# A change to a kernel

A Trainium2 kernel in raw Bass. Each change is traced through the code before it is run; then its result is given, and at the end why.

## The inputs

From the reference program:

~~~python
kernel_name = 'mk_decoder_postln_d4_seqx_r8_a9c818'
~~~

The reference program's inputs, by name, type and shape:

~~~text
x: float32 [16, 64, 128]
ctx_1024: float32 [16, 64, 128]
mask_BxSx1_ff1: float32 [16, 64, 1]
mask_BxS2_bk0: bool [16, 64]
mask_SxS2_bk1: bool [64, 64]
mask_Bx1xSxS2_ik1: int32 [16, 1, 64, 64]
L0_attn_Wq_w: float32 [128, 128]
L0_attn_Wq_b: float32 [128]
L0_attn_Wk_w: float32 [128, 128]
L0_attn_Wk_b: float32 [128]
L0_attn_Wv_w: float32 [128, 128]
L0_attn_Wv_b: float32 [128]
L0_attn_Wo_w: float32 [128, 128]
L0_attn_Wo_b: float32 [128]
L0_attn_Ww_w: float32 [16, 128]
L0_attn_Ww_b: float32 [16]
L0_attn_Wr_w: float32 [16, 128]
L0_attn_Wr_b: float32 [16]
L0_xattn_WQ: float32 [128, 128]
L0_xattn_bQ: float32 [128]
L0_xattn_WK: float32 [128, 128]
L0_xattn_bK: float32 [128]
L0_xattn_WV: float32 [128, 128]
L0_xattn_bV: float32 [128]
L0_xattn_WO: float32 [128, 128]
L0_xattn_bO: float32 [128]
L0_ffn_wqkv: float32 [2, 128, 1536]
L0_ffn_q_scale: float32 [2, 64]
L0_ffn_k_scale: float32 [2, 64]
L0_ffn_wo: float32 [2, 512, 128]
L0_ffn_ln_g: float32 [2, 128]
L0_ffn_ln_b: float32 [2, 128]
L0_ffn_w1: float32 [2, 128, 682]
L0_ffn_b1: float32 [2, 682]
L0_ffn_w2: float32 [2, 341, 128]
L0_ffn_b2: float32 [2, 128]
L1_attn_W_qkv: float32 [384, 128]
L1_xattn_Wq: float32 [128, 128]
L1_xattn_bq: float32 [128]
L1_xattn_Wk: float32 [128, 128]
L1_xattn_bk: float32 [128]
L1_xattn_Wv: float32 [128, 128]
L1_xattn_bv: float32 [128]
L1_xattn_Wo: float32 [128, 128]
L1_xattn_bo: float32 [128]
L1_ffn_scores: float32 [512, 8]
L1_ffn_expert_weights: float32 [512, 2]
L1_ffn_top_experts: int32 [512, 2]
L1_ffn_w1: float32 [128, 1024]
L1_ffn_w2: float32 [1024, 128]
L2_attn_W_in: float32 [128, 128]
L2_attn_b_in: float32 [128]
L2_attn_W_out: float32 [128, 128]
L2_attn_b_out: float32 [128]
L2_attn_decay: float32 []
L2_attn_mix: float32 []
L2_xattn_Wqkv: float32 [128, 384]
L2_xattn_bqkv: float32 [384]
L2_xattn_Wo: float32 [128, 128]
L2_xattn_bo: float32 [128]
L2_ffn_w_router: float32 [16, 128]
L2_ffn_gate_up_proj: float32 [16, 128, 512]
L2_ffn_down_proj: float32 [16, 256, 128]
L2_ffn_w_gate: float32 [256, 128]
L2_ffn_w_up: float32 [256, 128]
L2_ffn_w_down: float32 [128, 256]
L3_attn_W_q: float32 [128, 128]
L3_attn_W_k: float32 [128, 128]
L3_attn_W_v: float32 [128, 128]
L3_attn_W_o: float32 [128, 128]
L3_attn_b_o: float32 [128]
L3_attn_rel_emb: float32 [511, 8]
L3_xattn_Wq: float32 [128, 128]
L3_xattn_Wk: float32 [128, 128]
L3_xattn_Wv: float32 [128, 128]
L3_xattn_Wo: float32 [128, 128]
L3_ffn_Wg: float32 [8, 128]
L3_ffn_W1: float32 [8, 128, 512]
L3_ffn_b1: float32 [8, 512]
L3_ffn_W2: float32 [8, 512, 128]
L3_ffn_b2: float32 [8, 128]
~~~

## The kernel

This version passes the check below. Parts that the changes do not touch are left out, as marked.

~~~python
from contextlib import ExitStack
import numpy as np
import concourse.bass as bass
from concourse import mybir
ALU = mybir.AluOpType
ACT = mybir.ActivationFunctionType
F32 = mybir.dt.float32
I32 = mybir.dt.int32
U8 = mybir.dt.uint8
BF16 = mybir.dt.bfloat16
AX = mybir.AxisListType
P = 128
B, S = 16, 64
TOK = B * S
HALF = TOK // 2
NB = HALF // S
NT = HALF // P
HID = int(P * 4 * 2 / 3)
CH = [(0, 128), (128, 128), (256, HID - 256)]
EPS = 1e-5
BIG = 3e38
NE2, NF2 = 16, 256
NE3, NF3 = 8, 512
ATT = ["x0", "a1", "x1", "x2", "a3", "x3"]
FIRST = [("Aw", 416), ("Ab", 416), ("ident", 128), ("blocks", 128), ("seq_of", 8), ("neghalf", 1)]
REST = [("Ao", 128), ("Abo", 128), ("fold", 64), ("par16", 2), ("par32", 2), ("pair16", 8), ("pair32", 16),
# ... lines 27 to 37 left out
EARLY = []
# ... lines 39 to 41 left out
def columns(names):
    at, n = {}, 0
    for name, w in names:
        at[name] = (n, w)
        n += w
    return at, n
class Tally:
    def __init__(self):
        self.count = {}
    def __call__(self, sem, n=1):
        self.count[id(sem)] = self.count.get(id(sem), 0) + n
        return self.count[id(sem)]
    def now(self, sem):
        return self.count.get(id(sem), 0)
ATT_STEPS = {'kv': -0.01, 'project': 0, 'scores': 1.91, 'turn': 2.92, 'values': 3.93, 'fold': 5.24, 'residual': 6.25, 'finish': 7.26}
REL_STEPS = {'kv': -0.01, 'project': 0, 'rel': 1.01, 'scores': 3.92, 'turn': 4.93, 'values': 5.94, 'fold': 7.25, 'residual': 8.26, 'finish': 9.27}
TAIL_STEPS = {'back': 0, 'residual': 1.0, 'finish': 2.0}
CONTEXT_EARLY = (3, 1)
STRIDE = 1.0
GAP = 1.4
EMA_STEPS = {"mix": 0, "inner": 1.01, "back": 2.02, "residual": 3.03, "finish": 4.04}
SHIFT = {('dve', 'finish'): -0.5}
# ... lines 64 to 80 left out
def lagged(steps, n):
    for i in range(n + len(steps)):
        for lag, step in sorted(enumerate(steps), key=lambda s: s[1] != "rotate"):
            if 0 <= i - lag < n:
                yield step, i - lag
LOCAL = ["rotate", "turn_qk", "scores", "soft", "turn", "values", "out", "shift", "stats", "norm"]
MIX0 = ["project", "scale", "state", "mix"]
def decoder(nc, small, early, xperm, xtok, ctxT, mrow, mcol, mtok, pad_rows, att_rows, ik_rows, exw,
            gup, down, e3w1, e3w2, out):
    at, width = columns(FIRST + REST)
    eat, ewidth = columns(EARLY)
    n_first = sum(n for _, n in FIRST)
    scratch = nc.dram_tensor("rel_scratch", (NB, P * 512), F32, kind="Internal")
    with ExitStack() as ctx:
        def sb(name, shape, dt=F32):
            return ctx.enter_context(nc.sbuf_tensor(name, shape, dt))
        def sem(name):
            return ctx.enter_context(nc.semaphore(name))
        W = sb("W", [P, width])
        big = sb("big", [P, ewidth + NT * 1024])
        pairs = sb("pairs", [P, 8, HALF])
        X = sb("X", [P, NT, P])
        X1 = sb("X1", [P, NT, P])
        XB = sb("XB", [P, NT, P])
        XT = sb("XT", [P, HALF])
        HT = sb("HT", [P, NB, S])
        CT = sb("CT", [P, HALF])
        Q = sb("Q", [P, NB, 2, S])
        VX = sb("VX", [P, NT, 8, 34])
# ... lines 110 to 115 left out
        ON = sb("ON", [P, NT, 2, P])
# ... lines 117 to 135 left out
        YF = sb("YF", [P, HALF])
        G = sb("G", [P, 4, HALF])
        OTall = sb("OTall", [P, B, S])
        OTh = sb("OTh", [P, HALF])
        lg = sb("lg", [P, NT, 16])
        one = sb("one", [P, NT, 16])
# ... lines 142 to 145 left out
        col = sb("col", [P, 8, NT])
        oneT = sb("oneT", [NE2, HALF], BF16)
        pick = sb("pick", [NE2, NE2, P], BF16)
        gT = sb("gT", [NE3, HALF])
        QM = sb("QM", [P, 4, 2, 2, S])
        PM = sb("PM", [P, 4, 2, P])
        HS = sb("HS", [P, 2, 2, S])
        ss = sb("ss", [P, NT, 16])
        rn = sb("rn", [P, NT, 16])
        def w(name, a=0, b=None):
            o, n = at[name]
            return W[:, o + a:o + (n if b is None else b)]
        def early_w(name, a=0, b=None):
            o, n = eat[name]
            return big[:, o + a:o + (n if b is None else b)]
        M1, M2 = pairs[:, 0:4, :], pairs[:, 4:8, :]
        RAW = big[:, ewidth:ewidth + NT * 1024].rearrange("p (t i n) -> p t i n", t=NT, i=2)
        KT = [pT[:, 1, 0:4, :], pT[:, 1, 4:8, :]]
# ... lines 164 to 166 left out
        VS = G
        RB = [QM[:, 0:2].rearrange("p a b c q -> p (a b c q)"), QM[:, 2:4].rearrange("p a b c q -> p (a b c q)"),
              PM[:, 0:2].rearrange("p a b q -> p (a b q)"), PM[:, 2:4].rearrange("p a b q -> p (a b q)")]
        def room(a, n, pattern, **k):
            return big[:, a:a + n].rearrange(pattern, **k)
        XP = big[:, 0:HALF]
        Z = room(512, 832, "p (j n) -> p j n", j=2)
        SQ = room(1536, 512, "p (j n) -> p j n", j=2)
        RN = room(2048, 64, "p (j n) -> p j n", j=2)
        SS = room(2112, 64, "p (j n) -> p j n", j=2)
        SG = room(2176, 64, "p (j n) -> p j n", j=2)
        QK = room(2304, 512, "p (j n) -> p j n", j=2)
        VW = room(2816, 256, "p (j n) -> p j n", j=2)
        VJ = room(3072, 2048, "p (j s n) -> p j s n", j=2, s=8)
        AM = room(5120, 2048, "p (j s n) -> p j s n", j=2, s=8)
# ... lines 182 to 186 left out
        bank = [ctx.enter_context(nc.psum_tensor(f"bank{i}", [P, 512], F32)) for i in range(8)]
        S0, S1, T0, T1, F0, F1, OB, YB = bank
        first_in = sem("first_in")
        rest_in = sem("rest_in")
        pool_init = sem("pool_init")
        init_pool = sem("init_pool")
        init_dve = sem("init_dve")
        init_act = sem("init_act")
        turn_done = sem("turn_done")
        go_pe, go_act, go_dve, go_pool = (sem(f"go_{e}") for e in ("pe", "act", "dve", "pool"))
        turn_sems = [turn_done]
        def tsem(name):
            q = sem(name)
            turn_sems.append(q)
            return q
        xp_in, x_in, ctx_in, masks_in, ew_in = (tsem(n) for n in ("xp_in", "x_in", "ctx_in", "masks_in", "ew_in"))
        f0_in, f1_in, g_in, e2_in, e3_in = (tsem(n) for n in ("f0_in", "f1_in", "g_in", "e2_in", "e3_in"))
        rel_stored = [tsem(f"rel_stored{i}") for i in range(2)]
        rel_back = [tsem(f"rel_back{i}") for i in range(4)]
        out_sent = tsem("out_sent")
        dve_link, act_link, pool_link = tsem("dve_link"), tsem("act_link"), tsem("pool_link")
        (proj_full, qT_full, state_full, mix_full, qv_full, k_full, scored, turned, valued, folded, y_full,
         x_turned, qk_full, rot_full, shifted, restored, normed, up_full, down_full, rel_full, logit_full,
         choice_full, picked, gate_full, o3_full, v2_full, valued2, b2_full) = (tsem(n) for n in (
             "proj_full", "qT_full", "state_full", "mix_full", "qv_full", "k_full", "scored", "turned",
             "valued", "folded", "y_full", "x_turned", "qk_full", "rot_full", "shifted", "restored", "normed",
             "up_full", "down_full", "rel_full", "logit_full", "choice_full", "picked", "gate_full", "o3_full", "v2_full", "valued2",
             "b2_full"))
        (sig_ready, qT_ready, ot_stored, k_split, exped, pt_ready, o_ready, xt_ready, squared, raw_ready, v2_ready, qm_ready,
         kt_ready, pm_ready, ot_ready, hs_ready, h2_ready, act_ready, yf_ready, rel_ready, choice_ready,
         gt_ready) = (tsem(n) for n in (
             "sig_ready", "qT_ready", "ot_stored", "k_split", "exped", "pt_ready", "o_ready", "xt_ready", "squared", "raw_ready",
             "v2_ready", "qm_ready", "kt_ready", "pm_ready", "ot_ready", "hs_ready", "h2_ready", "act_ready",
             "yf_ready", "rel_ready", "choice_ready", "gt_ready"))
        (z_ready, ss_ready, qk_ready, vw_ready, am_ready, qv_split, capped, mx_ready, centered, on_ready,
         var_ready, x_ready, summed, m2_ready, rotated, zr_ready, sum_ready, x1_ready, back_used, hn_ready, h_ready, rel_added, y_used,
         inp_ready, ema_ready, lg_ready, one_ready, xs_ready, xe_ready, o3_used, gap_ready, acc_ready) = (
             tsem(n) for n in (
                 "z_ready", "ss_ready", "qk_ready", "vw_ready", "am_ready", "qv_split", "capped",
                 "mx_ready", "centered", "on_ready", "var_ready", "x_ready", "summed", "m2_ready", "rotated", "zr_ready", "sum_ready",
# ... lines 227 to 234 left out
            "a1": dict(i=1, heads=16, scale=8 ** -0.5, mask=None, ctx=False),
            "x1": dict(i=2, heads=16, scale=8 ** -0.5, mask=None, ctx=True),
            "x2": dict(i=3, heads=32, scale=4 ** -0.5, mask=1, ctx=True),
            "a3": dict(i=4, heads=16, scale=8 ** -0.5, mask="rel", ctx=False),
            "x3": dict(i=5, heads=16, scale=8 ** -0.5, mask=2, ctx=True),
        }
        BIASED = ("a0", "x0", "x1", "ema", "x2", "a3")
        LAST_NORM = 12 * NT
        def tile(ap, t):
            return ap[:, t * P:(t + 1) * P]
        def PR(t):
            return pr[:, t % 2, 0:4, :, :].rearrange("p h b k -> p (h b k)")
        def keys(u):
            return pairs[:, :, (u % 4) * P:(u % 4 + 1) * P]
        def bc(ap, shape, dim):
            return ap.unsqueeze(dim).to_broadcast(shape)
        block = ctx.enter_context(nc.Block())
        @block.sync
        def _(sp):
            def next_turn(used=turn_sems):
                sp.wait_ge(turn_done, 4)
                for q in used:
                    sp.sem_clear(q)
                for q in (go_pe, go_act, go_dve, go_pool):
                    sp.sem_inc(q, 1)
            sp.dma_start(W[:, 0:n_first], small[:, 0:n_first]).then_inc(first_in, 16)
            sp.dma_start(XP, xperm[:, 0:HALF]).then_inc(xp_in, 16)
            sp.dma_start(W[:, n_first:], small[:, n_first:]).then_inc(rest_in, 16)
            state_sems = [turn_done, xp_in, dve_link, act_link, proj_full, qT_full, state_full, mix_full, sig_ready,
                          qT_ready, ot_stored, z_ready, ss_ready, sq_ready, rn_ready, qk_ready, vw_ready, am_ready,
                          vj_ready]
            next_turn(state_sems)
            sp.dma_start(XP, xperm[:, HALF:]).then_inc(xp_in, 16)
            next_turn(state_sems)
            with sp.Fori(0, 2) as it:
                sp.dma_start(X[:, :, :], xtok[:, bass.ds(it * NT, NT), :]).then_inc(x_in, 16)
                sp.dma_start(CT[:, :], ctxT[:, bass.ds(it * HALF, HALF)]).then_inc(ctx_in, 16)
                sp.dma_start(m_row[:, :, :], mrow[:, bass.ds(it * NB, NB), :]).then_inc(masks_in, 16)
                sp.dma_start(m_col[:, :], mcol[:, bass.ds(it * NB, NB)]).then_inc(masks_in, 16)
                sp.dma_start(m_tok[:, :], mtok[:, bass.ds(it * NT, NT)]).then_inc(masks_in, 16)
                sp.dma_start(m_pad[:, :, :], pad_rows[:, bass.ds(it * NB, NB), :]).then_inc(masks_in, 16)
                sp.dma_start(m_att[:, :], att_rows).then_inc(masks_in, 16)
                sp.dma_start(m_ik[:, :, :], ik_rows[:, bass.ds(it * NB, NB), :]).then_inc(masks_in, 16)
                sp.dma_start(ew2[:, :, :], exw[:, bass.ds(it * NT, NT), :]).then_inc(ew_in, 16)
                a1, a2 = eat["f1.wqkv"][0], eat["g.w1"][0]
                sp.dma_start(big[:, 0:a1], early[:, 0:a1]).then_inc(f0_in, 16)
                sp.dma_start(big[:, a1:a2], early[:, a1:a2]).then_inc(f1_in, 16)
                sp.dma_start(big[:, a2:ewidth], early[:, a2:ewidth]).then_inc(g_in, 16)
                sp.wait_ge(down_full, 3)
                for e in range(0, NE2, 4):
                    sp.dma_start(gu_w[:, e:e + 4, :], gup[e:e + 4].rearrange("e p n -> p e n")).then_inc(e2_in, 16)
                    for c in range(2):
                        sp.dma_start(dn_w[:, e:e + 4, c, :], down[e:e + 4, c * P:(c + 1) * P, :].rearrange(
                            "e p n -> p e n")).then_inc(e2_in, 16)
                sp.wait_ge(down_full, 4)
                for e in range(0, NE3, 4):
                    sp.dma_start(w1_w[:, e:e + 4, :], e3w1[e:e + 4].rearrange("e p n -> p e n")).then_inc(e3_in, 16)
                    for c in range(4):
                        sp.dma_start(w2_w[:, e:e + 4, c, :], e3w2[e:e + 4, c * P:(c + 1) * P, :].rearrange(
                            "e p n -> p e n")).then_inc(e3_in, 16)
                for t in range(NT):
                    for b in (2 * t, 2 * t + 1):
                        sp.wait_ge(rel_ready, b + 1)
                        sp.dma_start(scratch.ap()[b].rearrange("(p n) -> p n", n=512),
                                     G[:, b % 4, :]).then_inc(rel_stored[b % 2], 16)
                    for b in (2 * t, 2 * t + 1):
                        sp.wait_ge(rel_stored[b % 2], 16 * (t + 1))
                        if b >= 4:
                            sp.wait_ge(rel_added, b - 3)
                        for c in range(2):
                            skew = bass.AP(tensor=scratch, offset=b * P * 512 + c * S * 512 + S - 1,
                                           ap=[[511, S], [1, 512]])
                            sp.dma_start(RB[b % 4][c * S:(c + 1) * S, :], skew).then_inc(rel_back[b % 4], 16)
                for t in range(NT):
                    sp.wait_ge(x_ready, LAST_NORM - NT + t + 1)
                    sp.dma_start(out[:, bass.ds(it * NT + t, 1), :], X[:, t:t + 1, :]).then_inc(out_sent, 16)
                sp.wait_ge(out_sent, 16 * NT)
                next_turn()
        @block.tensor
        def _(pe):
            due = Tally()
            hold = {}
            def fill(b, used_by):
                if b in hold:
                    pe.wait_ge(*hold[b])
                hold[b] = (used_by, due(used_by))
                return bank[b]
            def end_of_turn():
                pe.drain().then_inc(turn_done, 1)
                pe.wait_ge(go_pe, 1)
                pe.sem_clear(go_pe)
                hold.clear()
                due.count.clear()
            mm = pe.matmul
            ident = w("ident")
            pe.wait_ge(first_in, 16)
            with pe.Fori(0, 2):
                pe.wait_ge(xp_in, 16)
                for step, g in lagged(MIX0, 4):
                    j = g % 2
                    if step == "project":
                        ps = fill(j, z_ready)
                        mm(ps[:, 0:416], tile(XP, g), w("Aw"), start=True, stop=True).then_inc(proj_full, 1)
                    if step == "state":
                        pe.wait_ge(qk_ready, due(qk_ready))
                        pe.transpose(fill(2, qT_ready)[:, 0:P], QK[:, j, 0:P], ident).then_inc(qT_full, 1)
                        pe.wait_ge(vj_ready, due(vj_ready))
                        for h in range(2):
                            mm(fill(4 + h, am_ready)[:, :], QK[:, j, P:2 * P],
                               VJ[:, j, 4 * h:4 * h + 4, :].rearrange("p s n -> p (s n)"),
                               start=True, stop=True).then_inc(state_full, 1)
                    if step == "mix":
                        pe.wait_ge(am_ready, 2 * g + 2)
                        pe.wait_ge(qT_ready, g + 1)
                        ps = fill(6, ot_stored)
                        for c in range(8):
                            last = mm(ps[:, 16 * c:16 * c + 16], AM[:, j, c, :], QTp[:, j, 16 * c:16 * c + 16],
                                      start=True, stop=True)
                        last.then_inc(mix_full, 1)
                end_of_turn()
            def x_to_features(src, t, b=6):
                pe.transpose(fill(b, xt_ready)[:, 0:P], src[:, t, :], ident).then_inc(x_turned, 1)
            def chain(*stages):
                at_ = {}
                for name, step, u, t, s_ in chain_order(stages, "pe"):
                    a = att.get(name)
                    if a:
                        wide = a["heads"] == 16
                        V, blk = (VX, 34) if wide else (VX32, 18)
                        src = CT if a["ctx"] else XT
                    if step == "inner":
                        pe.wait_ge(inp_ready, due(inp_ready))
                        mm(fill(4, act_ready)[:, 0:P], w("ema.in"), tile(YF, t), start=True, stop=True).then_inc(up_full, 1)
                    if step == "back":
                        ps = fill(7, y_used)
                        if name == "a0":
                            mm(ps[:, 0:P], tile(OTh, t), w("Ao"), start=True, stop=True).then_inc(y_full, 1)
                        elif name == "ema":
                            pe.wait_ge(ema_ready, due(ema_ready))
                            mm(ps[:, 0:P], tile(G[:, 1, :], t), w("ema.out"), start=True, stop=True).then_inc(y_full, 1)
# ... lines 375 to 435 left out
            def first_ffn(l):
# ... lines 437 to 447 left out
                for step, t in lagged(LOCAL, NT):
                    if step == "turn_qk":
                        for i, used in enumerate((qm_ready, kt_ready)):
                            z = (zr_ready, zk_ready)[i]
                            pe.wait_ge(z, due(z))
                            ps = fill(2 + i, used)
                            for p in range(4):
                                last = pe.transpose(tile(ps, p), RAW[:, t, i, p * P:(p + 1) * P], ident)
                            last.then_inc(rot_full, 1)
                            o["qk"[i], t] = due.now(used)
                    if step == "scores":
                        pe.wait_ge(qm_ready, o["q", t])
# ... lines 460 to 505 left out
                def up(c):
                    a, n = CH[c]
                    for i, b in enumerate((4, 5)):
                        ps = fill(b, h_ready if i == 0 else act_ready)
                        mm(ps[0:n, :], early_w(f"f{l}.w1", i * HID + a, i * HID + a + n), XT[:, :],
                           start=True, stop=True).then_inc(up_full, 1)
# ... lines 512 to 549 left out
            def logits(name, n):
                pe.wait_ge(xt_ready, due.now(xt_ready))
                ps = fill(6, lg_ready)
                for t in range(NT):
                    last = mm(ps[:, t * n:(t + 1) * n], tile(XT, t), w(name), start=True, stop=True)
                last.then_inc(logit_full, 1)
            def top1_ffn():
# ... lines 557 to 571 left out
                def choose(k):
                    mm(fill(0, xe_ready)[:, :], pick[:, k - 1, :], oneT[:, :], start=True,
                       stop=True).then_inc(picked, 1)
# ... lines 575 to 591 left out
                for t in range(NT):
                    x_to_features(XB, t, 5)
                pe.wait_ge(*hold[1])
                pe.wait_ge(e2_in, 16 * 12)
                choose(1)
# ... lines 597 to 604 left out
            def top2_ffn():
                logits("e3.r", NE3)
                act_at = {}
                def up(e):
                    for c in range(4):
                        mm(fill(4 + c % 2, act_ready)[:, :], w1_w[:, e, c * P:(c + 1) * P], XT[:, :],
                           start=True, stop=True).then_inc(up_full, 1)
                    act_at[e] = due.now(act_ready)
# ... lines 613 to 621 left out
                pe.wait_ge(e3_in, 16 * 10)
                up(0)
                pe.wait_ge(one_ready, due(one_ready))
                ps = fill(0, gt_ready)
                for t in range(NT):
                    last = pe.transpose(ps[0:NE3, t * P:(t + 1) * P], gate[:, t, 0:NE3], ident)
                last.then_inc(gate_full, 1)
                pe.wait_ge(*hold[0])
                ps = fill(1, acc_ready)
                for t in range(NT):
                    last = mm(tile(ps, t), tile(gT, t), w("e3.b2")[0:NE3, :], start=True, stop=True)
                last.then_inc(b2_full, 1)
                for e in range(1, NE3 + 1):
                    if e < NE3:
                        up(e)
                    down_(e - 1)
            pe.wait_ge(rest_in, 16)
            pe.wait_ge(init_pool, 1)
            with pe.Fori(0, 2):
                pe.wait_ge(oth_ready, due(oth_ready))
                chain("a0", "x0")
                pe.wait_ge(init_dve, 1)
                pe.wait_ge(init_act, 1)
                first_ffn(0)
                first_ffn(1)
                chain("f1", "a1", "x1")
                gelu_ffn()
                chain("gelu", "ema", "x2")
                top1_ffn()
                chain("top1", "a3", "x3")
                top2_ffn()
                end_of_turn()
        @block.scalar
        def _(act):
            due = Tally()
            def end_of_turn():
                act.drain().then_inc(turn_done, 1)
                act.wait_ge(go_act, 1)
                act.sem_clear(go_act)
                due.count.clear()
            def inverse_roots(dst, src):
                act.wait_ge(ss_ready, due(ss_ready))
                act.activation(src, src, ACT.Ln).then_inc(act_link, 1)
                act.wait_ge(act_link, due(act_link))
                act.activation(dst, src, ACT.Exp, scale=-0.5).then_inc(rn_ready, 1)
            act.wait_ge(first_in, 16)
            with act.Fori(0, 2) as it:
                for step, g in lagged(MIX0, 4):
                    j = g % 2
                    if step == "project":
                        act.wait_ge(z_ready, g + 1)
                        act.activation(SQ[:, j, :], Z[:, j, 0:256], ACT.Square).then_inc(sq_ready, 1)
                        act.activation(SG[:, j, :], Z[:, j, 384:416], ACT.Exp, scale=-1.0).then_inc(sig_ready, 1)
                        inverse_roots(RN[:, j, :], SS[:, j, :])
                    if step == "state":
                        act.wait_ge(qT_full, g + 1)
                        act.copy(QTp[:, j, :], T0[:, 0:P]).then_inc(qT_ready, 1)
                    if step == "mix":
                        act.wait_ge(mix_full, g + 1)
                        act.copy(OTall[:, :, bass.ds(it * 32 + g * 8, 8)],
                                 OB[:, 0:P].rearrange("p (j i) -> p i j", i=16)).then_inc(ot_stored, 1)
                end_of_turn()
            def stream_out(t, shifted_too):
                act.wait_ge(x_turned, due(x_turned))
                if shifted_too:
                    src = OB[:, 0:P].rearrange("p (b k) -> p b k", b=2)
                    act.copy(HT[0:S, 2 * t:2 * t + 2, :], src[0:S])
                    act.copy(HT[S:P, 2 * t:2 * t + 2, 1:S], src[S:P, :, 0:S - 1]).then_inc(xt_ready, 1)
                else:
                    act.copy(tile(XT, t), OB[:, 0:P]).then_inc(xt_ready, 1)
            def chain(*stages):
                for name, step, u, t, s_ in chain_order(stages, "act"):
                    a = att.get(name)
                    if step == "inner":
                        act.wait_ge(up_full, due(up_full))
                        act.activation(tile(G[:, 0, :], t), F0[:, 0:P], ACT.Relu, bias=w("ema.bin")).then_inc(act_ready, 1)
                    if step == "kv":
                        act.wait_ge(k_full, due(k_full))
                        pair = w("pair16") if a["heads"] == 16 else w("pair32")
                        for p in range(8):
                            g = 8 * s_ + p
                            last = act.activation(keys(u)[:, p, :], F1[:, 0:P], ACT.Identity,
                                                  bias=bkm[:, a["i"], g:g + 1], scale=pair[:, g:g + 1])
                        last.then_inc(k_split, 1)
                    if step == "rel":
                        for b in (2 * t, 2 * t + 1):
                            act.wait_ge(rel_full, b + 1)
                            if b >= 4:
                                act.wait_ge(rel_stored[b % 2], 16 * ((b - 4) // 2 + 1))
                            act.copy(G[:, b % 4, :], bank[6 + b % 2][:, :]).then_inc(rel_ready, 1)
                    if step == "scores":
                        ready = centered if a["mask"] is None else pcentered
                        due(scored, 2)
                        for b in range(2):
                            act.wait_ge(ready, due(ready))
                            act.activation(pr[:, u % 2, :, b, :],
                                           sm[:, 2 * (u % 2) + b, :].rearrange("p (h k) -> p h k", h=8),
                                           ACT.Exp, scale=a["scale"]).then_inc(exped, 1)
                    if step == "turn":
                        for h in range(2):
                            act.wait_ge(turned, due(turned))
                            act.copy(pT[:, u % 2, 4 * h:4 * h + 4, :],
                                     bank[2 + h][:, :].rearrange("p (h n) -> p h n", h=4)).then_inc(pt_ready, 1)
                    if step == "fold":
                        act.wait_ge(folded, due(folded))
                        act.copy(oT[:, t % 2, :], F0[:, 0:P]).then_inc(o_ready, 1)
                    if step == "finish":
                        stream_out(t, name == "x0")
            def output(bias=None):
                act.wait_ge(down_full, due(down_full))
                if bias is None:
                    act.copy(YF[:, :], OB[:, :]).then_inc(yf_ready, 1)
                else:
                    act.activation(YF[:, :], OB[:, :], ACT.Identity, bias=bias).then_inc(yf_ready, 1)
# ... lines 736 to 803 left out
            def gelu_ffn():
                for c in range(8):
                    act.wait_ge(up_full, due(up_full))
                    act.activation(G[:, c % 4, :], bank[4 + c % 2][:, :], ACT.Gelu_apprx_tanh).then_inc(act_ready, 1)
                output()
            def top1_ffn():
                def gates(k):
                    for c in range(2):
                        act.wait_ge(up_full, due(up_full))
                        act.activation(sm[:, 2 * (k % 2) + c, :], bank[4 + c][:, :], ACT.Silu).then_inc(act_ready, 1)
                        due(up_full)
# ... lines 815 to 825 left out
            def top2_ffn():
                due(lg_ready)
                def gelus(e):
                    h = G if e % 2 == 0 else sm
                    for c in range(4):
                        act.wait_ge(up_full, due(up_full))
                        act.activation(h[:, c, :], bank[4 + c % 2][:, :], ACT.Gelu,
                                       bias=w("e3.b1", 4 * e + c, 4 * e + c + 1)).then_inc(act_ready, 1)
                act.wait_ge(gap_ready, due(gap_ready))
                act.activation(col[:, 4, :], col[:, 3, :], ACT.Exp).then_inc(sig_ready, 1)
                gelus(0)
                act.wait_ge(gate_full, due(gate_full))
                act.copy(gT[:, :], S0[0:NE3, :]).then_inc(gt_ready, 1)
                for e in range(1, NE3):
                    gelus(e)
            act.copy(pick[:, :, :], bc(w("ident")[0:NE2, 0:NE2], [NE2, NE2, P], 2)).then_inc(init_act, 1)
            act.wait_ge(rest_in, 16)
            act.wait_ge(init_pool, 1)
            with act.Fori(0, 2):
                act.wait_ge(zeroed, 1)
                chain("a0", "x0")
                first_ffn(0)
                first_ffn(1)
                chain("f1", "a1", "x1")
                gelu_ffn()
                chain("gelu", "ema", "x2")
                top1_ffn()
                chain("top1", "a3", "x3")
                top2_ffn()
                end_of_turn()
        @block.vector
        def _(dve):
            due = Tally()
            def link(ins):
                ins.then_inc(dve_link, 1)
                dve.wait_ge(dve_link, due(dve_link))
            def end_of_turn():
                dve.drain().then_inc(turn_done, 1)
                dve.wait_ge(go_dve, 1)
                dve.sem_clear(go_dve)
                due.count.clear()
            tt, ts, stt = dve.tensor_tensor, dve.tensor_scalar, dve.scalar_tensor_tensor
            dve.wait_ge(first_in, 16)
            with dve.Fori(0, 2):
                for step, g in lagged(MIX0, 4):
                    j = g % 2
                    if step == "project":
                        if g >= 2:
                            dve.wait_ge(sig_ready, g - 1)
                            dve.wait_ge(vw_ready, g - 1)
                        dve.wait_ge(proj_full, g + 1)
                        tt(Z[:, j, :], bank[j][:, 0:416], w("Ab"), ALU.add).then_inc(z_ready, 1)
                        dve.wait_ge(sq_ready, g + 1)
                        link(dve.tensor_reduce(SS[:, j, :], SQ[:, j, :].rearrange("p (h d) -> p h d", d=8), AX.X,
                                               ALU.add))
                        ts(SS[:, j, :], SS[:, j, :], 1e-24, None, ALU.max).then_inc(ss_ready, 1)
                    if step == "scale":
                        dve.wait_ge(rn_ready, g + 1)
                        dve.wait_ge(sig_ready, g + 1)
                        if g >= 2:
                            dve.wait_ge(vj_ready, g - 1)
                            dve.wait_ge(state_full, 2 * g - 2)
                        link(ts(SG[:, j, :], SG[:, j, :], 1.0, None, ALU.add))
                        link(dve.reciprocal(SG[:, j, :], SG[:, j, :]))
                        link(tt(RN[:, j, 0:16], RN[:, j, 0:16], SG[:, j, 16:32], ALU.mult))
                        tt(QK[:, j, :].rearrange("p (h d) -> p h d", d=8),
                           Z[:, j, 0:256].rearrange("p (h d) -> p h d", d=8),
                           bc(RN[:, j, :], [P, 32, 8], 2), ALU.mult).then_inc(qk_ready, 1)
                        tt(VW[:, j, :].rearrange("p (h d) -> p h d", d=8),
                           Z[:, j, 256:384].rearrange("p (h d) -> p h d", d=8),
                           bc(SG[:, j, 0:16], [P, 16, 8], 2), ALU.mult).then_inc(vw_ready, 1)
                    if step == "state":
                        if g >= 2:
                            dve.wait_ge(mix_full, g - 1)
                        for h in range(2):
                            dve.wait_ge(state_full, 2 * g + h + 1)
                            tt(AM[:, j, 4 * h:4 * h + 4, :], bank[4 + h][:, :].rearrange("p (s n) -> p s n", s=4),
                               bc(w("blocks"), [P, 4, P], 1), ALU.mult).then_inc(am_ready, 1)
                end_of_turn()
            dve.wait_ge(rest_in, 16)
            for name in ATT:
                a = att[name]
                n = a["heads"] // 2
                ts(bkm[:, a["i"], 0:n], w("pair16") if n == 8 else w("pair32"), w(f"{name}.bk"), None, ALU.mult)
            tt(relp[:, :, :], bc(w("rel"), [P, 8, S], 1), bc(w("pair16"), [P, 8, S], 2), ALU.mult)
            for l in range(2):
                for i, (table, scale) in enumerate((("cosq", "qs"), ("sinq", "qsr"), ("cosk", "ks"), ("sink", "ksr"))):
                    tt(rot[:, l, i, :], w(table), w(f"f{l}.{scale}"), ALU.mult)
            ts(w("not_first"), w("not_first"), w("decay"), None, ALU.mult)
            ts(omix[:, :], w("mix"), -1.0, 1.0, ALU.mult, ALU.add).then_inc(init_dve, 1)
            dve.wait_ge(init_dve, 1)
            def stats(src, t):
                link(dve.bn_stats(st[:, t % 2, :], src))
                dve.bn_aggr(mv[:, t % 2, :], st[:, t % 2, :]).then_inc(var_ready, 1)
            def finish(src, t):
                dve.wait_ge(rstd_ready, due(rstd_ready))
                ts(X[:, t, :], src, mv[:, t % 2, 0:1], rstd[:, t % 2, :], ALU.subtract, ALU.mult).then_inc(x_ready, 1)
                due(x_ready)
            def own_norms_done():
                if due.now(x_ready):
                    dve.wait_ge(x_ready, due.now(x_ready))
            def mask_x0():
                dve.wait_ge(masks_in, 16 * 6)
                c0 = cap[:, 0, :, :]
                link(tt(c0, m_row[:, :, :], bc(m_col[:, :], [P, NB, S], 2), ALU.mult))
                link(ts(c0, c0, 0.0, BIG, ALU.is_gt, ALU.mult))
                link(ts(c0, c0, -BIG, 10.0, ALU.add, ALU.mult))
                link(ts(c0, c0, BIG, None, ALU.add))
# ... lines 934 to 942 left out
            def chain(*stages):
                used = {}
                cleared = False
                xb_at = {}
                for name, step, u, t, s_ in chain_order(stages, "dve"):
# ... lines 948 to 979 left out
                    if step == "scores":
                        if name == "x0" and u == 0:
                            mask_x0()
                        if u % 2 in used:
                            dve.wait_ge(exped, used[u % 2])
                        for b in range(2):
                            slot = 2 * (u % 2) + b
# ... lines 987 to 1003 left out
                            dve.tensor_reduce(top, dst, AX.X, ALU.max).then_inc(mx_ready, 1)
                        used[u % 2] = due(exped, 2)
                    if step == "values":
                        dve.wait_ge(valued, due(valued))
                        o = OB[:, 0:8 * blk].rearrange("p (h n) -> p h n", h=8)
                        link(dve.reciprocal(rs[:, u % 2, :, :], o[:, :, 2 * n:2 * n + 2]))
                        if not cleared:
                            dve.wait_ge(on_clear, due(on_clear))
                            cleared = True
# ... lines 1013 to 1048 left out
                def rotate(t, i):
                    dve.wait_ge(m1_ready, due(m1_ready))
                    dve.wait_ge(m2_ready, due(m2_ready))
                    tt(RAW[:, t, i, :], M1[:, (2 * t + i) % 4, :], M2[:, (2 * t + i) % 4, :],
                       ALU.add).then_inc(rotated, 1)
# ... lines 1054 to 1112 left out
            def gelu_ffn():
                masks_x2_x3()
                due(act_ready, 8)
                dve.wait_ge(ew_ready, due(ew_ready))
            def choose_first(dst, src, n, table):
                link(dve.tensor_reduce(col[:, 0, :], src, AX.X, ALU.max))
                link(tt(tmp[:, :, 0:n], src, bc(col[:, 0, :], [P, NT, n], 2), ALU.is_equal))
                link(tt(tmp[:, :, 0:n], tmp[:, :, 0:n], bc(table, [P, NT, n], 1), ALU.mult))
                link(dve.tensor_reduce(col[:, 1, :], tmp[:, :, 0:n], AX.X, ALU.max))
                return tt(dst, tmp[:, :, 0:n], bc(col[:, 1, :], [P, NT, n], 2), ALU.is_equal)
# ... lines 1123 to 1134 left out
                def hidden(k):
                    for c in range(2):
                        dve.wait_ge(act_ready, due(act_ready))
                        dve.wait_ge(up_full, UP_BEFORE_TOP1 + 4 * k + 2 * c + 2)
                        tt(sm[:, 2 * (k % 2) + c, :], bank[2 + c][:, :], sm[:, 2 * (k % 2) + c, :],
                           ALU.mult).then_inc(h_ready, 1)
                def tokens(k):
                    dve.wait_ge(picked, due(picked))
                    tt(G[:, k % 2, :], HT[:, :, :].rearrange("p b k -> p (b k)"), S0[:, :], ALU.mult).then_inc(xe_ready, 1)
# ... lines 1144 to 1171 left out
                for e in range(NE3):
                    dve.wait_ge(o3_full, e + 1)
                    if e >= 1:
                        dve.wait_ge(o3_used, e)
                    for t in range(NT):
                        last = stt(XB[:, t, :], tile(bank[2 + e % 2], t), gate[:, t, e:e + 1], XB[:, t, :],
                                   ALU.mult, ALU.add)
                    last.then_inc(o3_used, 1)
                dve.wait_ge(o3_used, NE3)
                for step, t in lagged(["residual", "finish"], NT):
                    if step == "residual":
                        own_norms_done()
                        stats(XB[:, t, :], t)
                    if step == "finish":
                        finish(XB[:, t, :], t)
            XT_BEFORE_EMA = 7 * NT
            UP_BEFORE_TOP1 = 2 * 3 * 2 + 8 + NT
            dve.wait_ge(init_pool, 1)
            with dve.Fori(0, 2):
                chain("a0", "x0")
                first_ffn(0)
                first_ffn(1)
                chain("f1", "a1", "x1")
                gelu_ffn()
                chain("gelu", "ema", "x2")
                top1_ffn()
                chain("top1", "a3", "x3")
                top2_ffn()
                end_of_turn()
        @block.gpsimd
        def _(pool):
            due = Tally()
            def link(ins):
                ins.then_inc(pool_link, 1)
                pool.wait_ge(pool_link, due(pool_link))
            def end_of_turn():
                pool.drain().then_inc(turn_done, 1)
                pool.wait_ge(go_pool, 1)
                pool.sem_clear(go_pool)
                due.count.clear()
            tt, ts = pool.tensor_tensor, pool.tensor_scalar
            half = w("neghalf")
            pool.wait_ge(first_in, 16)
            with pool.Fori(0, 2):
                for step, g in lagged(MIX0, 4):
                    j = g % 2
                    if step == "scale":
                        pool.wait_ge(vw_ready, g + 1)
                        if g >= 2:
                            pool.wait_ge(state_full, 2 * g - 2)
                        tt(VJ[:, j, :, :], bc(VW[:, j, :], [P, 8, P], 1), bc(w("seq_of"), [P, 8, P], 2),
                           ALU.mult).then_inc(vj_ready, 1)
                end_of_turn()
            pool.memset(VX[:, :, :, :], 0.0)
            pool.memset(VX32[:, :, :, :], 0.0).then_inc(pool_init, 1)
            pool.wait_ge(pool_init, 1)
            n_init = 1
            for b in range(2):
                r = slice(b * S, (b + 1) * S)
                for v, c in ((VX, 32), (VX32, 16)):
                    pool.memset(v[r, :, :, c + b:c + b + 1], 1.0).then_inc(pool_init, 1)
                    n_init += 1
                    pool.wait_ge(pool_init, n_init)
            pool.sem_inc(init_pool, 1)
            pool.wait_ge(rest_in, 16)
            def norms(n=NT):
                for t in range(n):
                    rstds(t)
            def rstds(t):
                pool.wait_ge(var_ready, due(var_ready))
                link(ts(veps[:, t % 2, :], mv[:, t % 2, 1:2], EPS, None, ALU.add))
                tt(rstd[:, t % 2, :], veps[:, t % 2, :], half, ALU.pow).then_inc(rstd_ready, 1)
            def chain(*stages):
                at_ = {}
                if due.now(x_ready):
                    pool.wait_ge(x_ready, due.now(x_ready))
                if stages[-1] in ATT:
                    pool.memset(ON[:, :, :, :], 0.0).then_inc(on_clear, 1)
                for name, step, u, t, s_ in chain_order(stages, "pool"):
                    if step in ("project", "back") and name in BIASED and s_ == 0:
                        if t in at_:
                            pool.wait_ge(x_ready, at_[t])
                        if name == "x0":
                            link(ts(XB[:, t, :], w("x0.bo"), m_tok[:, t:t + 1], None, ALU.mult))
                            tt(XB[:, t, :], X[:, t, :], XB[:, t, :], ALU.add).then_inc(xb_ready, 1)
                        else:
                            b = w("Abo") if name == "a0" else w("ema.bout") if name == "ema" else w(f"{name}.bo")
                            tt(XB[:, t, :], X[:, t, :], b, ALU.add).then_inc(xb_ready, 1)
                    if step == "scores" and att[name]["mask"] is not None:
                        for b in range(2):
                            slot = 2 * (u % 2) + b
                            pool.wait_ge(mx_ready, due(mx_ready))
                            v = sm[:, slot, :].rearrange("p (h k) -> p h k", h=8)
                            tt(v, v, bc(mx[:, slot, :], [P, 8, S], 2), ALU.subtract).then_inc(pcentered, 1)
                    if step == "residual":
                        rstds(t)
                    if step == "finish":
                        at_[t] = due(x_ready)
            def first_ffn(l):
                for u in range(2 * NT):
                    pool.wait_ge(raw_ready, due(raw_ready))
                    if u >= 4:
                        pool.wait_ge(rotated, 2 * NT * l + u - 3)
                    t, i = divmod(u, 2)
                    tt(M1[:, u % 4, :].rearrange("p (h d) -> p h d", d=S),
                       RAW[:, t, i, :].rearrange("p (h d) -> p h d", d=S),
                       bc(rot[:, l, 2 * i, :], [P, 8, S], 1), ALU.mult).then_inc(m1_ready, 1)
                if l == 0:
                    pool.memset(ON[:, :, :, :], 0.0).then_inc(zeroed, 1)
                for step, t in lagged(LOCAL, NT):
                    if step == "rotate":
                        if t == 0:
                            pool.wait_ge(rn_ready, l + 1)
                        pool.wait_ge(rotated, 2 * NT * l + 2 * t + 2)
                        zk = RAW[:, t, 1, :].rearrange("p (h d) -> p h d", d=S)
                        tt(zk, zk, bc(rn[:, t, 8:16], [P, 8, S], 2), ALU.mult).then_inc(zk_ready, 1)
                    if step == "scores":
                        pool.wait_ge(mx_ready, due(mx_ready))
                        v = sm[:, t % 2, :].rearrange("p (h k) -> p h k", h=8)
                        tt(v, v, bc(mx[:, t % 2, :], [P, 8, S], 2), ALU.subtract).then_inc(pcentered, 1)
                    if step == "soft":
                        pool.wait_ge(sum_ready, due(sum_ready))
                        v = PR(t).rearrange("p (g k) -> p g k", g=8)
                        tt(v, v, bc(mx[:, 2 + t % 2, :], [P, 8, S], 2), ALU.mult).then_inc(pn_ready, 1)
                    if step == "stats":
                        rstds(t)
            pool.wait_ge(init_dve, 1)
            with pool.Fori(0, 2) as it:
                pool.tensor_copy(OTh[:, :].rearrange("p (i j) -> p i j", j=S),
                                 OTall[:, bass.ds(it * NB, NB), :]).then_inc(oth_ready, 1)
                pool.wait_ge(x_in, 16)
                pool.memset(QM[:, :, :, :, :], 0.0)
                pool.memset(PM[:, :, :, :], 0.0)
                pool.memset(HT[:, :, 0:1], 0.0)
                pool.memset(HS[:, :, :, :], 0.0).then_inc(zeroed, 1)
                pool.wait_ge(ew_in, 16)
                tt(ew[:, :].unsqueeze(2), ew2[:, :, 0:1], ew2[:, :, 1:2], ALU.add).then_inc(ew_ready, 1)
                pool.wait_ge(masks_in, 16 * 6)
                chain("a0", "x0")
                first_ffn(0)
                first_ffn(1)
                chain("f1", "a1", "x1")
                chain("gelu", "ema", "x2")
                chain("top1", "a3", "x3")
                norms()
                end_of_turn()
def tables():
    r = np.arange(P)
    q = r % S
    k = np.arange(S)
    one_hot = lambda a, n: (a[:, None] == np.arange(n)[None, :])
    half = np.arange(0, S, 2, dtype=np.float32)
    inv = (1.0 / 10000.0 ** (half / S)).astype(np.float32)
    pos = np.arange(S, dtype=np.float32)
    f = pos[:, None] * inv[None, :]
    f = np.concatenate([f, f], -1).astype(np.float64)
    base = (half + 0.4 * S) / (1.4 * S)
    power = (pos - S // 2) / (S // 2)
    scale = base[None, :].astype(np.float64) ** power[:, None]
# ... lines 1331 to 1333 left out
    c = {
# ... lines 1335 to 1337 left out
        "causal": np.where(q[:, None] >= k[None, :], BIG, -1e30),
        "not_first": np.broadcast_to(np.arange(HALF) % S != 0, (P, HALF)),
        "down16": np.broadcast_to(np.arange(16, 0, -1), (P, 16)), "down8": np.broadcast_to(np.arange(8, 0, -1), (P, 8)),
        "cosq": two(np.cos(f) * scale), "sinq": two(np.sin(f) * scale * sign),
# ... lines 1342 to 1345 left out
def pack(names, parts):
    out = np.zeros((P, sum(n for _, n in names)), np.float32)
    a = 0
    for name, n in names:
        v = parts[name]
        out[:v.shape[0], a:a + n] = v
        a += n
    return out
def rows(v):
    return np.broadcast_to(v.reshape(1, -1), (P, v.size))
def chunks(v):
    return v.reshape(-1, P, v.shape[-1]).transpose(1, 0, 2).reshape(P, -1)
def kernel(**inputs):
# ... lines 1359 to 1393 left out
    parts.update({
# ... lines 1395 to 1400 left out
        "rel": np.tile(i["L3_attn_rel_emb"][0:S].T, (16, 1)),
# ... lines 1402 to 1408 left out
    arrays = {
        "small": pack(FIRST + REST, parts), "early": pack(EARLY, parts),
        "xperm": x.transpose(2, 1, 0).reshape(P, TOK),
        "xtok": x.reshape(2 * NT, P, P).transpose(1, 0, 2),
        "ctxT": i["ctx_1024"].reshape(TOK, P).T,
# ... lines 1414 to 1423 left out
    for n, a in arrays.items():
        arrays[n] = a = np.ascontiguousarray(a)
        args.append(nc.dram_tensor(n, a.shape, mybir.dt.from_np(a.dtype), kind="ExternalInput").ap())
    y = nc.dram_tensor("y", (B, S, P), F32, kind="ExternalOutput").ap()
# ... lines 1428 to 1431 left out
~~~

## The check

Each version is built for the chip and then run in the instruction-level simulator with its race detector on. The run must end, and the outputs must be finite and agree with the reference within bounds. A version can fail by a data race, a semaphore race, a deadlock, NaN or inf, wrong values, a read of memory that it has not written, or a refusal by the build. The simulator fills memory that was never written with NaN and refuses most reads of bytes that still belong to an earlier tile.

## Change 1, to the kernel above

~~~diff
--- before.py
+++ after.py
@@ -204,6 +204,7 @@
         rel_stored = [tsem(f"rel_stored{i}") for i in range(2)]
         rel_back = [tsem(f"rel_back{i}") for i in range(4)]
         out_sent = tsem("out_sent")
+        dma_sems = turn_sems[1:]
         dve_link, act_link, pool_link = tsem("dve_link"), tsem("act_link"), tsem("pool_link")
         (proj_full, qT_full, state_full, mix_full, qv_full, k_full, scored, turned, valued, folded, y_full,
          x_turned, qk_full, rot_full, shifted, restored, normed, up_full, down_full, rel_full, logit_full,
@@ -251,21 +252,23 @@
         block = ctx.enter_context(nc.Block())
         @block.sync
         def _(sp):
-            def next_turn(used=turn_sems):
-                sp.wait_ge(turn_done, 4)
-                for q in used:
+            def clear(sems):
+                for q in sems:
                     sp.sem_clear(q)
+            def go():
                 for q in (go_pe, go_act, go_dve, go_pool):
                     sp.sem_inc(q, 1)
             sp.dma_start(W[:, 0:n_first], small[:, 0:n_first]).then_inc(first_in, 16)
-            sp.dma_start(XP, xperm[:, 0:HALF]).then_inc(xp_in, 16)
-            sp.dma_start(W[:, n_first:], small[:, n_first:]).then_inc(rest_in, 16)
             state_sems = [turn_done, xp_in, dve_link, act_link, proj_full, qT_full, state_full, mix_full, sig_ready,
                           qT_ready, ot_stored, z_ready, ss_ready, sq_ready, rn_ready, qk_ready, vw_ready, am_ready,
                           vj_ready]
-            next_turn(state_sems)
-            sp.dma_start(XP, xperm[:, HALF:]).then_inc(xp_in, 16)
-            next_turn(state_sems)
+            for half in range(2):
+                sp.dma_start(XP, xperm[:, half * HALF:(half + 1) * HALF]).then_inc(xp_in, 16)
+                go()
+                if half == 0:
+                    sp.dma_start(W[:, n_first:], small[:, n_first:]).then_inc(rest_in, 16)
+                sp.wait_ge(turn_done, 4)
+                clear(state_sems)
             with sp.Fori(0, 2) as it:
                 sp.dma_start(X[:, :, :], xtok[:, bass.ds(it * NT, NT), :]).then_inc(x_in, 16)
                 sp.dma_start(CT[:, :], ctxT[:, bass.ds(it * HALF, HALF)]).then_inc(ctx_in, 16)
@@ -276,6 +279,8 @@
                 sp.dma_start(m_att[:, :], att_rows).then_inc(masks_in, 16)
                 sp.dma_start(m_ik[:, :, :], ik_rows[:, bass.ds(it * NB, NB), :]).then_inc(masks_in, 16)
                 sp.dma_start(ew2[:, :, :], exw[:, bass.ds(it * NT, NT), :]).then_inc(ew_in, 16)
+                clear(q for q in turn_sems if q not in dma_sems)
+                go()
                 a1, a2 = eat["f1.wqkv"][0], eat["g.w1"][0]
                 sp.dma_start(big[:, 0:a1], early[:, 0:a1]).then_inc(f0_in, 16)
                 sp.dma_start(big[:, a1:a2], early[:, a1:a2]).then_inc(f1_in, 16)
@@ -308,8 +313,9 @@
                 for t in range(NT):
                     sp.wait_ge(x_ready, LAST_NORM - NT + t + 1)
                     sp.dma_start(out[:, bass.ds(it * NT + t, 1), :], X[:, t:t + 1, :]).then_inc(out_sent, 16)
+                sp.wait_ge(turn_done, 4)
                 sp.wait_ge(out_sent, 16 * NT)
-                next_turn()
+                clear(dma_sems)
         @block.tensor
         def _(pe):
             due = Tally()
@@ -321,14 +327,16 @@
                 return bank[b]
             def end_of_turn():
                 pe.drain().then_inc(turn_done, 1)
+                hold.clear()
+                due.count.clear()
+            def start_of_turn():
                 pe.wait_ge(go_pe, 1)
                 pe.sem_clear(go_pe)
-                hold.clear()
-                due.count.clear()
             mm = pe.matmul
             ident = w("ident")
             pe.wait_ge(first_in, 16)
             with pe.Fori(0, 2):
+                start_of_turn()
                 pe.wait_ge(xp_in, 16)
                 for step, g in lagged(MIX0, 4):
                     j = g % 2
@@ -638,6 +646,7 @@
             pe.wait_ge(rest_in, 16)
             pe.wait_ge(init_pool, 1)
             with pe.Fori(0, 2):
+                start_of_turn()
                 pe.wait_ge(oth_ready, due(oth_ready))
                 chain("a0", "x0")
                 pe.wait_ge(init_dve, 1)
@@ -656,9 +665,10 @@
             due = Tally()
             def end_of_turn():
                 act.drain().then_inc(turn_done, 1)
+                due.count.clear()
+            def start_of_turn():
                 act.wait_ge(go_act, 1)
                 act.sem_clear(go_act)
-                due.count.clear()
             def inverse_roots(dst, src):
                 act.wait_ge(ss_ready, due(ss_ready))
                 act.activation(src, src, ACT.Ln).then_inc(act_link, 1)
@@ -666,6 +676,7 @@
                 act.activation(dst, src, ACT.Exp, scale=-0.5).then_inc(rn_ready, 1)
             act.wait_ge(first_in, 16)
             with act.Fori(0, 2) as it:
+                start_of_turn()
                 for step, g in lagged(MIX0, 4):
                     j = g % 2
                     if step == "project":
@@ -842,6 +853,7 @@
             act.wait_ge(rest_in, 16)
             act.wait_ge(init_pool, 1)
             with act.Fori(0, 2):
+                start_of_turn()
                 act.wait_ge(zeroed, 1)
                 chain("a0", "x0")
                 first_ffn(0)
@@ -861,12 +873,14 @@
                 dve.wait_ge(dve_link, due(dve_link))
             def end_of_turn():
                 dve.drain().then_inc(turn_done, 1)
+                due.count.clear()
+            def start_of_turn():
                 dve.wait_ge(go_dve, 1)
                 dve.sem_clear(go_dve)
-                due.count.clear()
             tt, ts, stt = dve.tensor_tensor, dve.tensor_scalar, dve.scalar_tensor_tensor
             dve.wait_ge(first_in, 16)
             with dve.Fori(0, 2):
+                start_of_turn()
                 for step, g in lagged(MIX0, 4):
                     j = g % 2
                     if step == "project":
@@ -1188,6 +1202,7 @@
             UP_BEFORE_TOP1 = 2 * 3 * 2 + 8 + NT
             dve.wait_ge(init_pool, 1)
             with dve.Fori(0, 2):
+                start_of_turn()
                 chain("a0", "x0")
                 first_ffn(0)
                 first_ffn(1)
@@ -1206,13 +1221,15 @@
                 pool.wait_ge(pool_link, due(pool_link))
             def end_of_turn():
                 pool.drain().then_inc(turn_done, 1)
+                due.count.clear()
+            def start_of_turn():
                 pool.wait_ge(go_pool, 1)
                 pool.sem_clear(go_pool)
-                due.count.clear()
             tt, ts = pool.tensor_tensor, pool.tensor_scalar
             half = w("neghalf")
             pool.wait_ge(first_in, 16)
             with pool.Fori(0, 2):
+                start_of_turn()
                 for step, g in lagged(MIX0, 4):
                     j = g % 2
                     if step == "scale":
@@ -1297,6 +1314,7 @@
                         rstds(t)
             pool.wait_ge(init_dve, 1)
             with pool.Fori(0, 2) as it:
+                start_of_turn()
                 pool.tensor_copy(OTh[:, :].rearrange("p (i j) -> p i j", j=S),
                                  OTall[:, bass.ds(it * NB, NB), :]).then_inc(oth_ready, 1)
                 pool.wait_ge(x_in, 16)
~~~

### Trace

1. Hunks in order.
 - `dma_sems = turn_sems[1:]` is taken just after `out_sent`.
 - `next_turn` is split into `clear` and `go`. The state phase on SP becomes a Python loop over `half`, touching XP, W, `xp_in`, `rest_in`, `turn_done` and the go semaphores.
 - The main SP loop clears the non-DMA semaphores and calls `go()` after the small loads.
 - Its end waits for `turn_done`, then for `out_sent`, then clears `dma_sems`.
 - On PE, ACT, DVE and Pool, the go wait and clear move from `end_of_turn` to `start_of_turn`, placed first in both loops. `hold` and `due` are emptied in `end_of_turn`.

2. Contents of the slice. `turn_sems` begins with `turn_done`. It is followed by `xp_in, x_in, ctx_in, masks_in, ew_in`, then `f0_in, f1_in, g_in, e2_in, e3_in`, two `rel_stored`, four `rel_back`, and `out_sent`. The slice copies these 17 entries without `turn_done`, so later `tsem` calls do not grow it. The complement holds `turn_done` and every compute semaphore. Between them each turn semaphore is cleared once per main turn.

3. State phase by hand. For half 0, SP issues the first W load and the XP load of columns 0 to 512, then raises each go semaphore to 1. PE passes `first_in` at 16, passes go at 1, clears it to 0, and waits for `xp_in` 16. The other engines pass `first_in`, pass their own go and clear it in the same way. Each engine's `drain().then_inc(turn_done, 1)` brings `turn_done` to 4. SP passes and clears the 19 `state_sems`. For half 1, XP is loaded from columns 512 to 1024, `xp_in` rises from 0 to 16, and go rises to 1 again.

4. Can the second go increment meet an engine's clear of the first? Each engine clears its go before its own drain increment. SP raises it again only after `turn_done` reached 4, which needs all four drains. An engine that loops back early stands at go equal to 0. The clear is therefore ordered before the next increment.

5. Could XP be overwritten while PE reads it, or `xp_in` be cleared before its load landed? PE's wait for 16 and its reads precede its drain, and SP's clear and second load follow `turn_done` 4. Semaphore increments from a DMA are complete at 16, as the Trainium skill's page on DMA bandwidth and descriptors states. Both orders hold.

6. Leaving the state phase is the real change. Formerly every engine waited for go after its second state turn. Now each goes straight into its preamble while others may still work. Do preamble writes hit state data?
 - ACT writes `pick` from `ident`. `pick` is its own `sb` and `ident` lies in the first part of W, which is only read.
 - Pool zeroes `VX`, its own `sb`, and `VX32`, whose declaration is left out.
 - DVE writes `bkm`, `relp`, `rot` and `omix`, whose declarations are left out, and `not_first` in W. The state phase reads `Aw`, `Ab`, `ident`, `blocks` and `seq_of`, all in FIRST, while the preamble waits for `rest_in`.
 - State data lie in `big` rooms, in `OTall`, and in `QTp`, whose line is left out.
 No printed line puts a preamble target over a state buffer. No PSUM bank is written in a preamble.

7. Could SP's clear of the state semaphores erase a preamble increment? The preambles raise `init_act`, `init_dve`, `pool_init` and `init_pool`. All four are made with `sem`, not `tsem`, and none is in `state_sems`. Pool's preamble does not call `link`, and neither does DVE's. Nothing is lost.

8. Main turn 0. SP has passed the second `turn_done` 4, so `big`, OTall and the banks are quiet. It issues nine loads that increment only `x_in`, `ctx_in`, `masks_in` and `ew_in`, all kept out of the clear that follows. Six mask loads give 96, matching `16 * 6`. It then clears the compute semaphores and raises go. Pool's `tensor_copy` from OTall comes after its go, so ACT's last `ot_stored` write is ordered through ACT's drain, `turn_done`, SP and go. ACT's `wait_ge(zeroed, 1)` and PE's `oth_ready` wait also come after their go, so neither can see a stale value or be cleared under a wait.

9. Does any engine raise a turn semaphore before that first main clear? Each main loop begins with `start_of_turn()`. The preamble increments were listed in step 7. `turn_done` cannot rise before go. The clear has no concurrent increment.

10. The early weight loads into `big` follow go. The engines start without them, with `f0_in` already at 0. The waits on `f0_in` and `f1_in` are in `first_ffn` and the wait on `g_in` is in `gelu_ffn`, in lines that are left out. The first chain uses `w(...)` parts of W in its printed lines. In turn 0 the loads follow `turn_done`, and in turn 1 they follow the turn's end, so they overwrite no weights in use. `f0_in`, `f1_in` and `g_in` are not cleared again until this turn's end, so an early arrival is kept.

11. Turn 0 to turn 1. SP waits for `x_ready` per tile and sends X with `out_sent` reaching `16 * NT`, which is 64. `turn_done` at 4 is waited for first, then 64. Then `dma_sems` are cleared. Is any load still in flight to be counted in the next turn? `e2_in` receives 4 groups times 3, and PE waits for `16 * 12`. `e3_in` receives 2 times 5, and PE waits for `16 * 10`. Pool waits for `x_in`, `masks_in` and `ew_in`. The waits for `ctx_in`, `rel_back` and the early weights stand in left-out lines, and the diff removes none of them.

12. Turn 1 loads X before the compute semaphores are cleared. Are there still readers of the old X, CT, masks or ew2? All engines have drained and all four output DMAs have completed, so no reader remains. SP's own waits on `down_full` 3 and `rel_ready` come after the clear in program order, so the old high counts cannot satisfy them.

13. Could stale `turn_done` 4 satisfy turn 1's end wait? The complement clear at the top sets it to 0 before go, and increments need go. The wait needs four fresh drains.

14. Python tallies. `due` and `hold` are empty at the end of each traced body, as before, and `start_of_turn` adds no count. Main loop thresholds begin at 1 as in the earlier text. The `half` of SP and the `half` of Pool are locals of separate functions.

15. End of kernel. After turn 1 the compute semaphores and `turn_done` stay non-zero, but no instruction waits on them later. SP has waited for all drains and outputs, so the end is reached. The go counts balance: two state gos and two main gos against four `start_of_turn` passes per engine.

16. Weighing. No fault follows from the printed lines. The riskiest new access is the preamble running beside another engine's last state turn. It is closed by separate tensors (`pick`, `VX`), by the REST columns guarded by `rest_in`, and by semaphores outside `state_sems`. A hidden alias is the remaining doubt. The OTall read is closed by Pool's go after `turn_done` 4. The forecast is a pass.

Verdict before the run: it passes the check (chance of passing: 86 in 100).

### Result

The version passed the check.

## Why change 1 passed

A near version failed with a semaphore race:

~~~text
SemaphoreRace: SP (I-240) increments semaphore 107:go_pe from 0 to 1 but is not ordered after PE (I-456), which cleared it: on hardware the increment may land before that and be discarded.
~~~

From that version to this one:

~~~diff
--- before.py
+++ after.py
@@ -259,17 +259,15 @@
                 for q in (go_pe, go_act, go_dve, go_pool):
                     sp.sem_inc(q, 1)
-            def next_states():
-                sp.wait_ge(turn_done, 4)
-                clear(state_sems)
-                go()
             sp.dma_start(W[:, 0:n_first], small[:, 0:n_first]).then_inc(first_in, 16)
-            sp.dma_start(XP, xperm[:, 0:HALF]).then_inc(xp_in, 16)
-            sp.dma_start(W[:, n_first:], small[:, n_first:]).then_inc(rest_in, 16)
             state_sems = [turn_done, xp_in, dve_link, act_link, proj_full, qT_full, state_full, mix_full, sig_ready,
                           qT_ready, ot_stored, z_ready, ss_ready, sq_ready, rn_ready, qk_ready, vw_ready, am_ready,
                           vj_ready]
-            next_states()
-            sp.dma_start(XP, xperm[:, HALF:]).then_inc(xp_in, 16)
-            next_states()
+            for half in range(2):
+                sp.dma_start(XP, xperm[:, half * HALF:(half + 1) * HALF]).then_inc(xp_in, 16)
+                go()
+                if half == 0:
+                    sp.dma_start(W[:, n_first:], small[:, n_first:]).then_inc(rest_in, 16)
+                sp.wait_ge(turn_done, 4)
+                clear(state_sems)
             with sp.Fori(0, 2) as it:
                 sp.dma_start(X[:, :, :], xtok[:, bass.ds(it * NT, NT), :]).then_inc(x_in, 16)
@@ -339,4 +337,5 @@
             pe.wait_ge(first_in, 16)
             with pe.Fori(0, 2):
+                start_of_turn()
                 pe.wait_ge(xp_in, 16)
                 for step, g in lagged(MIX0, 4):
@@ -362,5 +361,4 @@
                         last.then_inc(mix_full, 1)
                 end_of_turn()
-                start_of_turn()
             def x_to_features(src, t, b=6):
                 pe.transpose(fill(b, xt_ready)[:, 0:P], src[:, t, :], ident).then_inc(x_turned, 1)
@@ -679,4 +677,5 @@
             act.wait_ge(first_in, 16)
             with act.Fori(0, 2) as it:
+                start_of_turn()
                 for step, g in lagged(MIX0, 4):
                     j = g % 2
@@ -694,5 +693,4 @@
                                  OB[:, 0:P].rearrange("p (j i) -> p i j", i=16)).then_inc(ot_stored, 1)
                 end_of_turn()
-                start_of_turn()
             def stream_out(t, shifted_too):
                 act.wait_ge(x_turned, due(x_turned))
@@ -883,4 +881,5 @@
             dve.wait_ge(first_in, 16)
             with dve.Fori(0, 2):
+                start_of_turn()
                 for step, g in lagged(MIX0, 4):
                     j = g % 2
@@ -918,5 +917,4 @@
                                bc(w("blocks"), [P, 4, P], 1), ALU.mult).then_inc(am_ready, 1)
                 end_of_turn()
-                start_of_turn()
             dve.wait_ge(rest_in, 16)
             for name in ATT:
@@ -1232,4 +1230,5 @@
             pool.wait_ge(first_in, 16)
             with pool.Fori(0, 2):
+                start_of_turn()
                 for step, g in lagged(MIX0, 4):
                     j = g % 2
@@ -1241,5 +1240,4 @@
                            ALU.mult).then_inc(vj_ready, 1)
                 end_of_turn()
-                start_of_turn()
             pool.memset(VX[:, :, :, :], 0.0)
             pool.memset(VX32[:, :, :, :], 0.0).then_inc(pool_init, 1)
~~~

The weak point is reusing each go semaphore. SP raises it and the engine clears it, so the next `sp.sem_inc(q, 1)` must be ordered after that clear.

In the near version, `next_states()` waited for `turn_done` 4, cleared, then called `go()`. PE's `start_of_turn()` stood after `end_of_turn()`, so the clear answering that go came after the drain increment SP had counted. After the second `next_states()`, the printed code leads SP to the main turn's small loads, clear and `go()`, with no intervening `turn_done` wait. That third increment is likely SP (I-240), and PE (I-456) is likely the clear after the second state turn. The message's rule is that an increment not ordered after the clear may be discarded.

Here `start_of_turn()` opens every state turn and main turn. PE therefore runs `pe.sem_clear(go_pe)` before that turn's `pe.drain().then_inc(turn_done, 1)`. SP runs `sp.wait_ge(turn_done, 4)` after each `go()` and before the next. `turn_done` is also cleared between gos, by `clear(state_sems)` or by the clear of non-DMA semaphores, so four fresh drains are needed. The other three engines have the same shape.

The trace in hindsight. The forecast was right. Step 4 decided it, by placing each go clear before that engine's drain increment and the next go after `turn_done` 4; step 13 carries this into the main turns, and step 15 counts four gos against four starts. The recounts hold: 17 DMA semaphores, 19 `state_sems`, nine small loads, mask waits of 96, and DMA counts of 12 and 10. Steps 6, 10 and 11 partly rested on left-out lines: the declarations of `bkm`, `relp` and `rot`, and the waits for `f0_in`, `ctx_in` and `rel_back`. The pass settles for the simulator the doubt about a hidden alias between preamble writes and state data. It shows nothing of this on the chip.

To carry over. When a change moves the wait and clear of a reused go semaphore, check for every pair of successive increments, including the one between two loops, that the consumer's clear precedes a signal the producer waits for before incrementing again.
